# A change to a kernel

A Trainium2 kernel in raw Bass. Each change is traced through the code before it is run; then its result is given, and at the end why.

## The reference

~~~python
import numpy as np
import jax
import jax.numpy as jnp
def _softmax(x, axis=-1):
    return jax.nn.softmax(x, axis=axis)
def _gelu(x):
    return jax.nn.gelu(x, approximate=True)
def _silu(x):
    return jax.nn.silu(x)
def _sigmoid(x):
    return jax.nn.sigmoid(x)
def _layernorm(x, axis=-1, eps=1e-05):
    m = jnp.mean(x, axis=axis, keepdims=True)
    v = jnp.var(x, axis=axis, keepdims=True)
    return (x - m) / jnp.sqrt(v + eps)
def _scatter_add(tgt, idx, src, axis=0):
    return tgt.at[idx].add(src)
def _segment_sum(src, seg, n):
    return jax.ops.segment_sum(src, seg, n)
kernel_name = 'mk_gnn_resnorm_d1_gnn_r8_f0331b'
def setup_inputs(seed: int=0):
    np.random.seed(seed)
    _w = jnp.asarray
    def _rec_inputs():
        import jax
        import jax.numpy as jnp
        _gk = jax.random.key(seed)
        x = -0.0002117 + 1 * jax.random.normal(jax.random.fold_in(_gk, 1), (6250, 512), jnp.float32)
        _s = jax.random.randint(jax.random.fold_in(_gk, 2), (50000,), 0, 6250, jnp.int32)
        _d = jax.random.randint(jax.random.fold_in(_gk, 3), (50000,), 0, 6250, jnp.int32)
        _loop = jnp.arange(6250, dtype=jnp.int32)
        src = jnp.concatenate([_s, _d, _loop])
        dst = jnp.concatenate([_d, _s, _loop])
        _o = jnp.argsort(dst, stable=True)
        src = src[_o]
        dst = dst[_o]
        return (x, src, dst)
    x, src, dst = _rec_inputs()
    def _L0_gnn_setup():
        import jax, jax.numpy as jnp
        import numpy as np
        N, D = (6250, 512)
        E = 50000
        P_POW, M_SCALE, EPS = (2, 2, 1e-10)
        def _layer_norm(x, gamma, beta, eps=1e-05):
            mu = jnp.mean(x, axis=-1, keepdims=True)
            var = jnp.mean(jnp.square(x - mu), axis=-1, keepdims=True)
            return (x - mu) * jax.lax.rsqrt(var + eps) * gamma + beta
        def _former(Q, V):
            Q = jax.nn.relu(_layer_norm(Q, 1.0, 0.0))
            H = jnp.sum(Q, axis=1, keepdims=True) ** P_POW
            m = (jnp.max(H) - jnp.min(H)) * M_SCALE
            H = jnp.pi / (2.0 * m) * H
            cosQ = Q * jnp.cos(H)
            sinQ = Q * jnp.sin(H)
            out = cosQ @ (cosQ.T @ V) + sinQ @ (sinQ.T @ V)
            norm = cosQ @ jnp.sum(cosQ, axis=0)[:, None] + sinQ @ jnp.sum(sinQ, axis=0)[:, None] + EPS
            return out / norm
        def _gcn(x, edge_index, Wg, bg):
            loop = jnp.arange(N, dtype=edge_index.dtype)
            src = jnp.concatenate([edge_index[0], loop])
            dst = jnp.concatenate([edge_index[1], loop])
            deg = jax.ops.segment_sum(jnp.ones_like(src, dtype=x.dtype), dst, num_segments=N)
            dinv = jax.lax.rsqrt(jnp.maximum(deg, 1e-12))
            coef = (dinv[src] * dinv[dst])[:, None]
            xw = x @ Wg
            return jax.ops.segment_sum(xw[src] * coef, dst, num_segments=N) + bg
        key = jax.random.key(seed)
        ks = jax.random.split(key, 10)
        s = 1.0 / np.sqrt(D)
        return {'x': jax.random.normal(ks[0], (N, D), dtype=jnp.float32), 'edge_index': jax.random.randint(ks[1], (2, E), 0, N, dtype=jnp.int64), 'Wq': jax.random.uniform(ks[2], (D, D), jnp.float32, -s, s), 'bq': jax.random.uniform(ks[3], (D,), jnp.float32, -s, s), 'Wv': jax.random.uniform(ks[4], (D, D), jnp.float32, -s, s), 'bv': jax.random.uniform(ks[5], (D,), jnp.float32, -s, s), 'Wg': jax.random.uniform(ks[6], (D, D), jnp.float32, -s, s), 'bg': jax.random.uniform(ks[7], (D,), jnp.float32, -s, s), 'gamma': jnp.ones((D,), jnp.float32), 'beta': jnp.zeros((D,), jnp.float32)}
    _L0_gnn_all = _L0_gnn_setup()
    _L0_gnn_in = {k: v for k, v in _L0_gnn_all.items() if k in ('Wq', 'bq', 'Wv', 'bv', 'Wg', 'bg', 'gamma', 'beta')}
    del _L0_gnn_all
    return {'x': x, 'src': src, 'dst': dst, 'L0_gnn_Wq': _L0_gnn_in['Wq'], 'L0_gnn_bq': _L0_gnn_in['bq'], 'L0_gnn_Wv': _L0_gnn_in['Wv'], 'L0_gnn_bv': _L0_gnn_in['bv'], 'L0_gnn_Wg': _L0_gnn_in['Wg'], 'L0_gnn_bg': _L0_gnn_in['bg'], 'L0_gnn_gamma': _L0_gnn_in['gamma'], 'L0_gnn_beta': _L0_gnn_in['beta']}
def reference(x, src, dst, L0_gnn_Wq, L0_gnn_bq, L0_gnn_Wv, L0_gnn_bv, L0_gnn_Wg, L0_gnn_bg, L0_gnn_gamma, L0_gnn_beta):
    import jax
    import jax.numpy as jnp
    def _L0_gnn_ref(x, edge_index, Wq, bq, Wv, bv, Wg, bg, gamma, beta):
        import jax, jax.numpy as jnp
        import numpy as np
        N, D = (6250, 512)
        E = 50000
        P_POW, M_SCALE, EPS = (2, 2, 1e-10)
        def _layer_norm(x, gamma, beta, eps=1e-05):
            mu = jnp.mean(x, axis=-1, keepdims=True)
            var = jnp.mean(jnp.square(x - mu), axis=-1, keepdims=True)
            return (x - mu) * jax.lax.rsqrt(var + eps) * gamma + beta
        def _former(Q, V):
            Q = jax.nn.relu(_layer_norm(Q, 1.0, 0.0))
            H = jnp.sum(Q, axis=1, keepdims=True) ** P_POW
            m = (jnp.max(H) - jnp.min(H)) * M_SCALE
            H = jnp.pi / (2.0 * m) * H
            cosQ = Q * jnp.cos(H)
            sinQ = Q * jnp.sin(H)
            out = cosQ @ (cosQ.T @ V) + sinQ @ (sinQ.T @ V)
            norm = cosQ @ jnp.sum(cosQ, axis=0)[:, None] + sinQ @ jnp.sum(sinQ, axis=0)[:, None] + EPS
            return out / norm
        def _gcn(x, edge_index, Wg, bg):
            loop = jnp.arange(N, dtype=edge_index.dtype)
            src = jnp.concatenate([edge_index[0], loop])
            dst = jnp.concatenate([edge_index[1], loop])
            deg = jax.ops.segment_sum(jnp.ones_like(src, dtype=x.dtype), dst, num_segments=N)
            dinv = jax.lax.rsqrt(jnp.maximum(deg, 1e-12))
            coef = (dinv[src] * dinv[dst])[:, None]
            xw = x @ Wg
            return jax.ops.segment_sum(xw[src] * coef, dst, num_segments=N) + bg
        Q = jax.nn.relu(x @ Wq + bq)
        V = x @ Wv + bv
        out = _former(Q, V) + _gcn(x, edge_index, Wg, bg) + V
        out = _layer_norm(out, gamma, beta)
        out = jax.nn.relu(out)
        return out
    edge_index = jnp.stack([src, dst])
    x = _layernorm(x + _L0_gnn_ref(x, edge_index, L0_gnn_Wq, L0_gnn_bq, L0_gnn_Wv, L0_gnn_bv, L0_gnn_Wg, L0_gnn_bg, L0_gnn_gamma, L0_gnn_beta), axis=-1)
    return x
_drawn_inputs = setup_inputs
def setup_inputs(seed=0):
    import zlib
    import numpy as np
    out = dict(_drawn_inputs(seed))
    spreads = {'L0_gnn_gamma': (1.0, 0.2), 'L0_gnn_beta': (0.0, 0.1)}
    factors = {}
    for name, (base, spread) in spreads.items():
        noise = np.random.default_rng([zlib.crc32(name.encode()), seed]).standard_normal(out[name].shape)
        drawn = base * np.exp(spread * noise) if base else spread * noise
        out[name] = jnp.asarray(drawn.astype(out[name].dtype))
    for name, factor in factors.items():
        out[name] = (out[name] * factor).astype(out[name].dtype)
    return out
~~~

## The kernel

This version passes the check below. Parts that the changes do not touch are left out, as marked.

~~~python
from contextlib import ExitStack
import numpy as np
import concourse.bass as bass
from concourse import mybir
F32 = mybir.dt.float32
F32R = mybir.dt.float32r
F16 = mybir.dt.float16
BF16 = mybir.dt.bfloat16
I32 = mybir.dt.int32
U32 = mybir.dt.uint32
U16 = mybir.dt.uint16
ALU = mybir.AluOpType
ACT = mybir.ActivationFunctionType
AX = mybir.AxisListType
P = 128
LEAD = 18
# ... lines 17 to 28 left out
def build_layer(nc, x, src, dst, Wq, bq, Wv, bv, Wg, bg, gamma, beta, out):
    N, D = x.shape
    E = src.shape[0]
    B = D // P
    TILES = -(-N // P)
    FULL = N // P
    TAIL = N - FULL * P
    CHUNKS = -(-E // P)
    GROUPS = -(-CHUNKS // P)
    GROUP, STAIRS = 9, 4
    HOTS = GROUP - STAIRS
    HIST_TILES = -(-CHUNKS // (3 * GROUP))
    SCALED = HIST_TILES + 4
    PER_TILE = 18
# ... lines 43 to 49 stand in the diff
    LN_EPS = 1e-5
    NORM_EPS = 1e-10
# ... lines 52 to 54 left out
    STEPS = TILES * PER_TILE
# ... lines 56 to 71 left out
    with ctx:
        def sb(name, shape, dt):
            return ctx.enter_context(nc.sbuf_tensor(name, shape, dt))
# ... lines 75 to 81 left out
        pairs = sb("pairs", [P, PAIRS, PAIR], F32)
        operands = sb("operands", [P, 8, D], F32R)
        stage = sb("stage", [P, 6, D], F32)
        combine = sb("combine", [P, D], F32)
        bias = sb("bias", [P, 2, D], F32)
        extra_row = sb("extra_row", [P, PAIR], F32)
        extra_hot = sb("extra_hot", [P, P], BF16)
        extra_index = sb("extra_index", [P, 1], U32)
        extra_dst = sb("extra_dst", [P, 1], F32)
        src_cols = sb("src_cols", [P, COLS], U16)
        dst_cols = sb("dst_cols", [P, COLS], F32)
        index_slots = sb("index_slots", [P, 2 * PER_TILE], U32)
        one_hot = sb("one_hot", [P, HOT, P], BF16)
# ... lines 95 to 106 stand in the diff
        row_sum = sb("row_sum", [P, TILES], F32)
        schedule = sb("schedule", [1, 3 * TILES], I32)
# ... lines 109 to 114 left out
        small = sb("small", [P, 16], F32)
        first_node = sb("first_node", [P, TILES], F32)
# ... lines 117 to 130 stand in the diff
        bias_raw = nodes[:, 12 * D:13 * D]
        neg = nodes[:, 40 * D:40 * D + COLS]
        degrees = nodes[:, 42 * D:42 * D + P]
        late = 44 * D
        dst_f = nodes[:, late:late + COLS]
        dst_mod = nodes[:, late + COLS:late + 2 * COLS]
        misc = nodes[:, late + 2 * COLS:late + 2 * COLS + 600]
        undo = nodes[:, late + 2 * COLS + 600:late + 2 * COLS + 600 + P]
        chunk_id = misc[:, 0:GROUPS]
# ... lines 140 to 145 left out
        stair_edge = combine[:, 0:3 * HIST_TILES * STAIRS]
        dst_div = extra_row[:, :].bitcast(BF16)[:, 0:COLS]
# ... lines 148 to 155 left out
        iota_bf = sb("iota_bf", [P, P], BF16)
        zero_bf = sb("zero_bf", [P, P], BF16)
        UNIT_AT, STAIR_AT = 0, 64
        raws = [nodes[:, (32 + n * B) * D:(32 + (n + 1) * B) * D].rearrange("p (k n) -> p k n", n=D)
                for n in range(3)]
        g_hi, g_lo = (gathered[:, n * B * D:(n + 1) * B * D].rearrange("p (b d) -> p b d", d=D) for n in range(2))
        row_ring = [gathered[:, n * PAIR:(n + 1) * PAIR] for n in range(RING)]
        def halves(row):
            return row[:, 0:D // 2].bitcast(F16), row[:, D // 2:D].bitcast(F16)
        def scale_of(row):
            return row[:, D:D + 1]
        def pairs_until(t):
            return 0 if t < SCALED else min(t - 3, (7 * (t - SCALED + 1)) // 2) if t < TILES else TILES
# ... lines 169 to 180 stand in the diff
            return ap[:, t * w:(t + 1) * w] if isinstance(t, int) else ap[:, bass.ds(t * w, w)]
        def dram_rows(ap, t, r):
# ... lines 183 to 190 left out
        def column(ap, c):
            return ap[:, c:c + 1] if isinstance(c, int) else ap[:, bass.ds(c, 1)]
# ... lines 193 to 201 stand in the diff
            "q_kept", "angle_ready", "cos_sin_ready", "m_summed", "m_hi", "moment_ready",
            "moment_hi", "sums_kept", "sums_turned", "cs_rounded", "o_products", "o_hi", "o_norm_ready", "o_stats1", "o_squared1", "o_squared2",
            "o_final", "o_scaled2", "dve_chain", "edges_f", "ident_ready", "raw_split",
            "edges_turned", "edges_kept", "limits_ready", "limits_turned", "ranges_ready",
            "ranges_turned", "schedule_ready", "dst_staged", "bins_used", "bins_ready", "g_x_split",
# ... lines 207 to 210 left out
            "affine_linked", "o_factors_linked", "g_raw_loaded", "q_raw_loaded", "v_raw_loaded",
# ... lines 212 to 224 left out
        def wait_apart(eng, semaphore, value):
            value = eng.to_reg(value) if not isinstance(value, int) else value
            eng.wait_ge(s["setup_done"], 1)
            eng.wait_ge(semaphore, value)
# ... lines 229 to 255 left out
        def in_flight(begin, tiles, q):
            for t in range(tiles):
                if 0 <= q - begin(t) <= DRAIN:
# ... lines 259 to 275 stand in the diff
                    sp.wait_ge(s["degrees_summed"], 1)
                else:
                    sp.wait_ge(s["g_x_turned"], freed(t, 2 if t < WIDE + 2 else 4))
# ... lines 279 to 287 stand in the diff
            sp.dma_start(bias[:, 0, :], row(bq)).then_inc(s["bias_loaded"], 16)
            sp.dma_start(bias[:, 1, :], row(bv)).then_inc(s["bias_loaded"], 16)
            sp.dma_start(bias_raw, row(bg)).then_inc(s["bias_loaded"], 16)
            def xt_view(t):
                return dram_rows(turned_x, t, P).rearrange("p (l d) -> p l d", d=D)
            def xt_store(t):
                sp.wait_ge(s["g_x_split"], done(t))
                both = plain(operands[:, :, :]).rearrange("p (l n) d -> p l n d", l=2)[:, :, t % 4, :]
                sp.dma_start(xt_view(t), both).then_inc(xt_stored[t % 4], 16)
            def table_store(t):
                sp.wait_ge(s["pair_split"], t + 1)
                sp.dma_start(dram_rows(table, t, P), pairs[:, t % PAIRS, :]).then_inc(pair_stored[t % PAIRS], 16)
            def x_load(t, j):
                sp.wait_ge(s["q_summed"], done(nth(FULL - QV_RING + j)) if t < QV_RING else freed(nth(t), QV_RING))
                both = plain(operands[:, :, :]).rearrange("p (l n) d -> p l n d", l=2)[:, :, 1 + j, :]
                sp.dma_start(both, xt_view(t)).then_inc(x_loaded[j], 16)
# ... lines 304 to 314 left out
            for n in range(4):
                sp.wait_ge(xt_stored[n], 16 * len(range(n, QV_TILES, 4)))
# ... lines 317 to 320 left out
            for n in range(PAIRS):
                sp.wait_ge(pair_stored[n], 16 * len(range(n, TILES, PAIRS)))
            def own_load(seq):
                sp.wait_ge(s["own_added"], freed(seq, 1))
                sp.dma_start(own_rows, dram_rows(table, seq, P)).then_inc(s["own_loaded"], 16)
            def combine_load(seq):
                sp.wait_ge(s["combined_stored"], seq * 16)
                sp.dma_start(combine[:, :], dram_rows(values, seq, P)).then_inc(s["combine_loaded"], 16)
            def v_load(g, t):
                sp.wait_ge(s["m_split"], freed(g, 2))
                sp.dma_start(stage[:, g % 2, :], dram_rows(values, t, P)).then_inc(mv_loaded[g % 2], 16)
            def combined_load(n):
                sp.wait_ge(o_stored[n % 4], n // 4 * 16)
                sp.wait_ge(s["combined_stored"], n * 16 + 16)
                sp.dma_start(stage[:, 2 + n % 4, :], dram_rows(combined, n, P)).then_inc(oc_loaded[n % 4], 16)
            def out_x_load(n, r):
                sp.wait_ge(s["o_stats2"], freed(n, 2))
                sp.dma_start(stage[0:r, n % 2, :], dram_rows(x, n, r)).then_inc(ox_loaded[n % 2], 16)
            for q in range(-HEAD, STEPS):
# ... lines 340 to 342 left out
                if q >= 0 and k == 8:
                    sp.wait_ge(v_stored[v_slot(seq)], 16 * (v_stores_before(seq) + 1))
# ... lines 345 to 348 left out
                if q == ANGLES:
                    for t in (FULL - 1, FULL, QV_TILES - 3, QV_TILES - 2, QV_TILES - 1):
                        sp.wait_ge(v_stored[v_slot(t)], 16 * (v_stores_before(t) + 1))
                    sp.wait_ge(s["v_kept"], done(TILES - 1))
                    sp.wait_ge(s["q_biased"], done(TILES - 1))
                    sp.dma_start(bias[:, 1, :], row(bg)).then_inc(s["rows_bias_loaded"], 16)
                    sp.dma_start(bias[:, 0, :], row(gamma)).then_inc(s["rows_bias_loaded"], 16)
# ... lines 356 to 362 left out
                if q == OUT_AT:
                    sp.wait_ge(s["moment_split"], 8)
                    sp.dma_start(bias[:, 1, :], row(beta)).then_inc(s["rows_bias_loaded"], 16)
# ... lines 366 to 369 left out
                        out_x_load(n, rows_of(n))
            for n in range(4):
# ... lines 372 to 379 stand in the diff
            pool.affine_select(out=ident[:, :], in_=ident[:, :], compare_op=ALU.not_equal, fill=1.0, base=0,
                               pattern=[[-1, P]], channel_multiplier=1).then_inc(s["consts_set"], 1)
            pool.iota(node_id[:, :], pattern=[[1, P]], base=0, channel_multiplier=0,
                      allow_small_or_imprecise_dtypes=True)
            pool.iota(iota_bf[:, :], pattern=[[1, P]], base=0, channel_multiplier=0,
                      allow_small_or_imprecise_dtypes=True)
            pool.iota(chunk_id, pattern=[[P, GROUPS]], base=0, channel_multiplier=1,
                      allow_small_or_imprecise_dtypes=True)
            pool.iota(first_node[:, :], pattern=[[P, TILES]], base=0, channel_multiplier=0,
                      allow_small_or_imprecise_dtypes=True)
# ... lines 390 to 395 stand in the diff
                               pattern=[[-1, P]], channel_multiplier=1).then_inc(s["undo_ready"], 1)
            pool.wait_ge(s["undo_ready"], 2)
            pool.affine_select(out=undo, in_=undo, compare_op=ALU.not_equal, fill=-0.5, base=1,
                               pattern=[[-1, P]], channel_multiplier=1).then_inc(s["undo_ready"], 1)
            pool.wait_ge(s["undo_ready"], 3)
            pool.affine_select(out=undo[:, 0:1], in_=undo[:, 0:1], compare_op=ALU.not_equal, fill=0.5, base=1 - P,
                               pattern=[[-1, 1]], channel_multiplier=1).then_inc(s["undo_ready"], 1)
# ... lines 403 to 407 left out
            def lay_out(seq):
                first = pool.value_load(column(schedule, seq), min_val=0, max_val=CHUNKS - 1)
                surplus = surplus_of(pool, seq)
# ... lines 411 to 416 stand in the diff
                    .then_inc(s["chunk_indexed"], 1)
                return surplus
            def gather_tile(seq, surplus):
                at = seq % 2 * PER_TILE
                pool.wait_ge(s["chunk_indexed"], done(seq))
                following = None
                for k in range(PER_TILE):
# ... lines 424 to 427 left out
                    pool.indirect_dma_start(
                        out=plain(row_ring[k % RING]), out_offset=None, in_=table,
                        in_offset=bass.IndirectOffsetOnAxis(ap=index_slots[:, at + k:at + k + 1], axis=0)
                    ).then_inc(landed[k % RING], 16)
                with pool.If(surplus > 0):
                    first, end = surplus_range(pool, seq)
# ... lines 434 to 440 stand in the diff
                        pool.indirect_dma_start(
                            out=extra_row[:, :], out_offset=None, in_=table,
# ... lines 443 to 450 left out
        def _(act):
            for name in ("g_x_hi", "g_kept", "stairs_ready", "q_rect", "q_root",
                         "q_kept", "m_hi", "o_hi", "o_root1", "o_root2", "o_scaled2"):
                act.sem_inc(s[name], LEAD)
# ... lines 455 to 460 stand in the diff
                x_hi = operands[:, t % 4, :].rearrange("p (b c) -> p b c", c=P)[:, :, 0:r]
# ... lines 462 to 471 left out
            def square(n):
                act.wait_ge(s["g_kept"], done(n))
                act.wait_ge(s["squared"], n)
                act.activation(squares_out, tile_of(nodes, n), ACT.Square, accum_out=column(row_square, n))\
                    .then_inc(s["squared"], 1)
            def pair_hi(n):
                act.wait_ge(s["factors_ready"], factors_for(n))
                act.wait_ge(pair_stored[n % PAIRS], n // PAIRS * 16)
                act.activation(halves(pairs[:, n % PAIRS, :])[0], tile_of(nodes, n), ACT.Copy,
                               scale=column(row_factor, n)).then_inc(s["pair_hi"], 1)
            def stairs(b):
# ... lines 483 to 486 left out
                last.then_inc(s["stairs_ready"], 1)
# ... lines 488 to 498 left out
            def q_normalise(t):
                q, st = q_tile(t), stats[:, nth(t) % 3, :]
                act.wait_ge(s["q_scaled"], done(nth(t)))
                act.activation(q, q, ACT.Relu, scale=st[:, 3:4], bias=st[:, 4:5],
                               accum_out=column(row_sum, t)).then_inc(s["q_kept"], 1)
            def beside_g(u):
                if QV_TILES <= u - 1 < TILES:
                    v_store(u - 1)
                    q_rectify(u - 1)
                if QV_TILES <= u - 2 < TILES:
                    q_root(u - 2)
                if QV_TILES <= u - 3 < TILES:
                    q_normalise(u - 3)
            g_step(0, 0, P)
            g_step(1, 1, P)
            for t in range(0, TILES):
                if t == 0:
                    act.wait_ge(s["columns_ready"], 1)
# ... lines 517 to 527 left out
                if t == 12:
                    act.wait_ge(s["bias_summed"], 1)
# ... lines 530 to 532 left out
                if t == 36:
                    act.wait_ge(s["raw_split"], 1 + 2 * B)
# ... lines 535 to 548 left out
            def store_combined(seq):
                act.wait_ge(s["gcn_combined"], done(seq))
                act.dma_start(dram_rows(combined, seq, P), combine[:, 0:D]).then_inc(s["combined_stored"], 16)
# ... lines 552 to 564 left out
            def o_round(n, slot):
                act.wait_ge(s["o_turned"], done(n))
# ... lines 567 to 623 left out
        def _(dve):
            def linked(name, item, count):
                step = [0]
                def link(ins, apart=False):
                    step[0] += 1
                    ins.then_inc(s[name], 1)
                    if apart:
                        wait_apart(dve, s[name], item * count + step[0])
                    else:
                        dve.wait_ge(s[name], item * count + step[0])
                return link
            link = linked("dve_chain", 0, 0)
            for name in ("g_x_split", "bins_ready", "own_added", "gcn_combined",
                         "v_kept", "q_biased", "q_stats", "q_scaled", "m_split", "o_split", "o_norm_ready",
                         "o_stats1", "o_stats2", "o_final", "chunk_hot"):
# ... lines 639 to 673 stand in the diff
            down = lambda ap: ap.unsqueeze(2).to_broadcast(wide)
            def factors(a, b):
                square, scale, factor = row_square[:, a:b], row_scale[:, a:b], row_factor[:, a:b]
                dve.wait_ge(s["squared"], b)
                link(dve.tensor_tensor(square, square, dinv[:, a:b], ALU.mult))
                link(dve.tensor_tensor(square, square, dinv[:, a:b], ALU.mult))
                link(dve.tensor_scalar(scale.bitcast(I32), square.bitcast(I32), 24, 23,
                                       ALU.arith_shift_right, ALU.arith_shift_left))
                link(dve.tensor_scalar(scale, scale, 2.0 ** 50, 2.0 ** -60, ALU.mult, ALU.max))
                link(dve.reciprocal(factor, scale))
                dve.tensor_tensor(own_scale[:, a:b], scale, dinv[:, a:b], ALU.mult)
                dve.tensor_tensor(factor, factor, dinv[:, a:b], ALU.mult).then_inc(s["factors_ready"], 1)
            def pair_split(n):
                pair = pairs[:, n % PAIRS, :]
                hi, lo = halves(pair)
                dve.wait_ge(s["pair_hi"], n + 1)
# ... lines 690 to 695 stand in the diff
                if 3 <= t < 3 + 4 * B and t % 2:
                    n, b = 1 + (t - 3) // (2 * B), (t - 3) // 2 % B
                    dve.wait_ge(s["raw_rounded"], n + 1)
                    dve.tensor_tensor(weights[:, 2 * n - 1, b, :], raws[n][:, b, :], plain(weights[:, 2 * n - 2, b, :]),
                                      ALU.subtract).then_inc(s["raw_split"], 1)
                if t == HIST_TILES:
                    dve.wait_ge(s["degrees_summed"], 1)
                    dve.tensor_copy(degrees, banks[5][:, 0:P]).then_inc(s["degrees_flat"], 1)
                if t == HIST_TILES + 1:
                    dve.wait_ge(s["degrees_turned"], 1)
                    dve.tensor_scalar(dinv[:, :], banks[6][:, 0:TILES], 1.0, 1e-12, ALU.add, ALU.max)                        .then_inc(s["degrees_kept"], 1)
# ... lines 707 to 747 left out
                if t == 41:
                    link(dve.tensor_tensor(col[0:TILES, 1:2], col[0:TILES, 1:2], col[0:TILES, 2:3], ALU.max))
                    dve.tensor_tensor(col[0:TILES, 3:4], col[0:TILES, 1:2], col[0:TILES, 2:3], ALU.subtract)                        .then_inc(s["ranges_ready"], 1)
# ... lines 751 to 753 left out
                if t == 45:
                    dve.wait_ge(s["schedule_ready"], 1)
                    dve.sem_inc(s["setup_done"], 1)
# ... lines 757 to 766 left out
            def g_split(t, n, r):
# ... lines 768 to 771 left out
                dve.tensor_tensor(x_lo, turned, plain(x_hi), ALU.subtract).then_inc(s["g_x_split"], 1)
            def v_keep(t):
# ... lines 774 to 776 left out
                dve.tensor_tensor(stage[:, 3 + slot, :], banks[2 + t % QV_RING if t < QV_TILES else 5][:, :], bias[:, 1, :],
                                  ALU.add).then_inc(s["v_kept"], 1)
            def q_bias(t):
                dve.wait_ge(s["q_summed"], done(nth(t)))
                dve.tensor_tensor(q_tile(t), banks[5 + t % QV_RING if t < QV_TILES else 0][:, :], bias[:, 0, :],
                                  ALU.add).then_inc(s["q_biased"], 1)
# ... lines 783 to 788 left out
            def q_factors(t):
                st = stats[:, nth(t) % 3, :]
                link = linked("factors_linked", nth(t), 1)
                dve.wait_ge(s["q_root"], done(nth(t)))
# ... lines 793 to 802 stand in the diff
                    q_factors(u - 3)
            g_split(0, 0, P)
            g_split(1, 1, P)
# ... lines 806 to 811 stand in the diff
                    bins(3 * t + 1)
                    bins(3 * t + 2)
                beside_g(t)
                between_tiles(t)
            for n in range(pairs_until(TILES - 2), pairs_until(TILES - 1)):
                pair_split(n)
            for group in FACTOR_GROUPS:
                if group[2] == TILES:
# ... lines 820 to 843 stand in the diff
                dve.wait_ge(s["own_loaded"], seq * 16 + 16)
                link = linked("own_linked", seq, 1)
                hi, lo = halves(own_rows)
                link(dve.scalar_tensor_tensor(combine[:, :], hi, column(own_scale, seq), combine[:, :],
                                              ALU.mult, ALU.add))
                dve.scalar_tensor_tensor(combine[:, :], lo, column(own_scale, seq), combine[:, :],
                                         ALU.mult, ALU.add).then_inc(s["own_added"], 1)
            def extra_chunks(seq, surplus):
                with dve.If(surplus > 0):
                    with dve.Fori(0, surplus):
# ... lines 854 to 860 stand in the diff
                dve.wait_ge(s["own_added"], done(seq))
                dve.wait_ge(s["gcn_summed"], done(seq))
                dve.scalar_tensor_tensor(combine[:, :], gcn_banks[seq % 2][:, :], column(dinv, seq), combine[:, :],
                                         ALU.mult, ALU.add).then_inc(s["gcn_combined"], 1)
# ... lines 865 to 867 left out
            def spread_extremes():
                dve.wait_ge(s["q_kept"], done(TILES - 1))
                link(dve.tensor_tensor(h, row_sum[:, :], row_sum[:, :], ALU.mult))
# ... lines 871 to 873 left out
                dve.tensor_scalar(small[:, 1:2], small[:, 1:2], -1.0, None, ALU.mult).then_inc(s["spread_step"], 1)
            def scale_angles():
# ... lines 876 to 881 left out
                dve.tensor_scalar(small[0:1, 6:7], small[0:1, 5:6], PI, None, ALU.mult).then_inc(s["spread_step"], 1)
            def reduce_angles():
# ... lines 884 to 893 left out
                dve.tensor_scalar(pair[:, :, 0], turns, -1.0, HALF_PI, ALU.mult, ALU.add).then_inc(s["angle_ready"], 1)
            def split_angles():
                dve.wait_ge(s["cs_rounded"], 1)
                dve.tensor_tensor(both_parts[:, :], ident[0:4, 0:2], ident[0:4, 2:4], ALU.add)
                dve.tensor_tensor(cs[:, :, 2:4], pair, plain(cs[:, :, 0:2]), ALU.subtract).then_inc(s["cs_split"], 1)
            def m_split(sweep, t):
# ... lines 900 to 905 left out
                dve.scalar_tensor_tensor(v_lo, stage[:, slot, :], column(cos_sin, t * 2 + sweep),
                                         plain(v_hi), ALU.mult, ALU.subtract).then_inc(s["m_split"], 1)
            def moments(sweep):
# ... lines 909 to 918 left out
                else:
                    dve.wait_ge(s["moment_split"], 4)
                for b in range(B):
                    at = 2 * b + sweep
                    dve.scalar_tensor_tensor(stage[:, 2 + b, :], bias[:, 1, :], moment_sums[:, at:at + 1],
                                             banks[3 + b][:, :], ALU.mult, ALU.add).then_inc(s["moment_ready"], 1)
                for b in range(B):
                    dve.wait_ge(s["moment_hi"], 4 * sweep + b + 1)
                    dve.tensor_tensor(weights[:, 2 * sweep + 1, b, :], stage[:, 2 + b, :],
                                      plain(weights[:, 2 * sweep, b, :]), ALU.subtract)\
                        .then_inc(s["moment_split"], 1)
            def o_split(n, slot):
                dve.wait_ge(s["o_hi"], done(n))
                dve.tensor_tensor(operands[:, 2 * slot + 1, :], turned_banks[slot][:, :],
                                  plain(operands[:, 2 * slot, :]), ALU.subtract).then_inc(s["o_split"], 1)
            def o_norm(n, slot):
# ... lines 935 to 943 left out
                dve.tensor_scalar(st[:, 4:6], pair, st[:, 7:8], None, ALU.mult).then_inc(s["o_norm_ready"], 1)
# ... lines 945 to 1038 left out
        def _(pe):
            for name in ("g_x_turned", "g_summed", "bins_used", "chunk_summed", "gcn_summed",
                         "v_summed", "q_summed", "m_summed", "o_turned", "o_normed", "o_products"):
                pe.sem_inc(s[name], LEAD)
            pe.sem_inc(s["extra_summed"], LEAD)
            extras_done = pe.alloc_register("pe_extras")
            pe.reg_mov(extras_done, 0)
            def products(out_ap, pairs, start, stop):
                for n, ((a_hi, a_lo), (b_hi, b_lo)) in enumerate(pairs):
                    pe.matmul(out_ap, a_hi, b_hi, start=start and n == 0, stop=False, skip_group_check=True)
                    pe.matmul(out_ap, a_hi, b_lo, start=False, stop=False, skip_group_check=True)
                    last = pe.matmul(out_ap, a_lo, b_hi, start=False, stop=stop and n == len(pairs) - 1,
# ... lines 1051 to 1065 stand in the diff
                    pe.matmul(banks[6][:, 0:TILES], ident[:, :], degrees[:, UNIT_AT:UNIT_AT + TILES],
                              start=True, stop=False, skip_group_check=True)
                    pe.matmul(banks[6][:, 0:TILES], undo, degrees[:, STAIR_AT:STAIR_AT + TILES],
                              start=False, stop=True, skip_group_check=True).then_inc(s["degrees_turned"], 1)
                if t == 37:
                    pe.wait_ge(s["limits_ready"], 1)
                    pe.matmul(banks[6][0:TILES, 0:P], lim_lo, ident[:, :], start=True, stop=True)
                    pe.matmul(banks[6][0:TILES, P:2 * P], lim_hi, ident[:, :], start=True, stop=True)\
# ... lines 1074 to 1090 left out
            def bins(b):
                half = b % 2
                pe.wait_ge(s["bins_ready"], done(b))
                pe.wait_ge(s["stairs_ready"], done(b))
# ... lines 1095 to 1107 left out
            def qv_beside_g(t):
                if t == QV_TILES:
                    pe.wait_ge(s["raw_split"], 1 + 2 * B)
# ... lines 1111 to 1116 left out
            def g_tile(t, n, r):
# ... lines 1118 to 1127 left out
                if t < HIST_TILES:
                    bins(3 * t + 1)
                    bins(3 * t + 2)
                if t == HIST_TILES - 1:
                    pe.matmul(banks[5][:, 0:P], zero_bf[:, :], zero_bf[:, :], start=False, stop=True,
                              skip_group_check=True).then_inc(s["degrees_summed"], 1)
                between_tiles(t)
# ... lines 1135 to 1141 stand in the diff
                g_tile(t, t % 2, rows_of(t))
            def chunk(seq, k):
# ... lines 1144 to 1147 left out
                pe.matmul(gcn_banks[seq % 2][:, :], one_hot[:, k % HOT, :], hi, start=k == 0, stop=False,
                          skip_group_check=True)
                pe.matmul(gcn_banks[seq % 2][:, :], one_hot[:, k % HOT, :], lo, start=False, stop=False,
                          skip_group_check=True).then_inc(s["chunk_summed"], 1)
            def end_tile(seq, surplus):
                with pe.If(surplus > 0):
                    with pe.Fori(0, surplus):
                        had = pe.snap(extras_done)
                        pe.wait_ge(s["extra_ready"], had + 1)
# ... lines 1157 to 1236 left out
            def o_turn(n, slot):
                pe.wait_ge(s["o_split"], freed(n, 2))
                pe.wait_ge(s["o_norm_ready"], freed(n, 2))
                turn(turned_banks[slot], q_tile(n), P).then_inc(s["o_turned"], 1)
# ... lines 1241 to 1274 left out
            for q in range(-HEAD, STEPS + DRAIN):
# ... lines 1276 to 1294 left out
                if q == OUT_AT:
                    pe.wait_ge(s["moment_split"], 8)
# ... lines 1297 to 1321 left out
~~~

## The check

Each version is built for the chip and then run in the instruction-level simulator with its race detector on. The run must end, and the outputs must be finite and agree with the reference within bounds. A version can fail by a data race, a semaphore race, a deadlock, NaN or inf, wrong values, a read of memory that it has not written, or a refusal by the build. The simulator fills memory that was never written with NaN and refuses most reads of bytes that still belong to an earlier tile.

## Change 1, to the kernel above

~~~diff
--- before.py
+++ after.py
@@ -43,7 +43,7 @@
     RING = 9
     HOT = 6
     PAIRS = 4
-    EARLY_SQUARES = 16
+    EARLY_SQUARES = 8
     AHEAD = 12
     LAY_OUT = 11
     COLS = GROUPS * P
@@ -95,12 +95,13 @@
         ident = sb("ident", [P, P], F32)
         ident_r = sb("ident_r", [P, P], F32R)
         node_id = sb("node_id", [P, P], F32)
-        tile_nodes = sb("tile_nodes", [P, 2, P], F32)
+        squares_out = sb("squares_out", [P, D], BF16)[:, :]
         row_square = sb("row_square", [P, TILES], F32)
         row_scale = sb("row_scale", [P, TILES], F32)
         row_factor = sb("row_factor", [P, TILES], F32)
         own_scale = sb("own_scale", [P, TILES], F32)
         dst_slots = sb("dst_slots", [P, 2 * PER_TILE], F32)
+        dst_in_tile = sb("dst_in_tile", [P, 2 * PER_TILE], F32)
         zeros_r = sb("zeros_r", [P, P], F32R)
         dinv = sb("dinv", [P, TILES], F32)
         cos_sin = sb("cos_sin", [P, 2 * TILES], F32)
@@ -117,14 +118,14 @@
         ones = sb("ones", [1, P], F32)
         banks = [bank(f"bank{n}") for n in range(8)]
         gcn_banks = banks[0:2]
-        edge_banks = banks[6], banks[7], banks[0], banks[4]
+        edge_banks = banks[6], banks[7], banks[0], banks[6]
         sum_rows = stage[0:4, 2, :]
         turned_banks = banks[2], banks[7]
         ln_eps = small[:, 15:16]
         part = lambda n, w=COLS: nodes[:, n * COLS:n * COLS + w]
         dst_nat = part(0).bitcast(I32)
-        src_nat = part(1).bitcast(I32)
-        src_f = part(2)
+        src_nat = part(12).bitcast(I32)
+        src_f = part(13)
         dst_i = part(3).bitcast(I32)
         mod_i = part(4).bitcast(I32)
         div_i = part(5).bitcast(I32)
@@ -169,12 +170,11 @@
         def squares_until(t):
             if t < HIST_TILES:
                 return min(t + 1, EARLY_SQUARES)
-            return min(t + 1, EARLY_SQUARES + 2 * (t - HIST_TILES + 1))
-        FACTOR_GROUPS = [(0, 16, SCALED - 1), (16, 22, SCALED), (22, 28, SCALED + 3), (28, 34, SCALED + 6),
+            return min(t + 1, EARLY_SQUARES + 3 * (t - HIST_TILES + 1))
+        FACTOR_GROUPS = [(0, 14, SCALED - 1), (14, 22, SCALED + 1), (22, 28, SCALED + 3), (28, 34, SCALED + 6),
                          (34, 40, SCALED + 9), (40, 45, SCALED + 11), (45, TILES, TILES)]
         def factors_for(n):
             return 1 + sum(n >= b for a, b, t in FACTOR_GROUPS)
-        squares_out = tile_nodes[:, :, :].rearrange("p a n -> p (a n)").bitcast(BF16)
         def plain(ap):
             return ap.bitcast(F32)
         def tile_of(ap, t, w=D):
@@ -193,9 +193,9 @@
         s = {}
         for name in (
             "setup_done", "pads_set", "dst_loaded", "src_loaded", "bias_loaded", "g_x_turned",
-            "pair_hi", "pair_split", "factors_ready", "squared", "tile_ids", "own_added", "own_linked", "own_loaded", "combined_stored",
+            "pair_hi", "pair_split", "factors_ready", "squared", "dst_placed", "own_added", "own_linked", "own_loaded", "combined_stored",
             "combine_loaded", "m_split", "v_kept", "q_biased", "rows_bias_loaded",
-            "moment_split", "o_turned", "consts_set", "columns_ready", "undo_ready", "stairs_ready", "bias_summed", "degrees_flat", "degrees_turned", "chunk_indexed", "extra_indexed",
+            "moment_split", "o_turned", "consts_set", "columns_ready", "undo_ready", "stairs_ready", "bias_summed", "degrees_flat", "degrees_turned", "chunk_indexed", "extra_indexed", "extra_staged",
             "chunk_summed", "extra_landed", "extra_summed", "raw_rounded",
             "g_summed", "g_x_hi", "g_kept", "degrees_kept", "root_taken",
             "gcn_combined", "q_summed", "q_rect", "q_stats", "q_root", "q_scaled",
@@ -259,17 +259,20 @@
                     yield t, q - begin(t)
         @block.sync
         def _(sp):
+            whole, left = (GROUPS - 1) * P, E // P - (GROUPS - 1) * P
+            def edge_views(nat):
+                return nat.rearrange("p (g e) -> p g e", e=P)
+            def full_groups(ap, nat, arrived):
+                sp.dma_start(edge_views(nat)[:, 0:GROUPS - 1, :],
+                             ap[0:whole * P].rearrange("(g p e) -> p g e", p=P, e=P)).then_inc(arrived, 16)
+            def last_group(ap, nat, arrived):
+                sp.dma_start(edge_views(nat)[0:left, GROUPS - 1, :],
+                             ap[whole * P:(whole + left) * P].rearrange("(p e) -> p e", e=P)).then_inc(arrived, 16)
+                sp.dma_start(edge_views(nat)[left:left + 1, GROUPS - 1, 0:E - E // P * P],
+                             ap[E // P * P:E].rearrange("(p e) -> p e", p=1)).then_inc(arrived, 16)
+            full_groups(dst, dst_nat, s["dst_loaded"])
             sp.wait_ge(s["pads_set"], 1)
-            for ap, nat, arrived in ((dst, dst_nat, s["dst_loaded"]), (src, src_nat, s["src_loaded"])):
-                view = nat.rearrange("p (g e) -> p g e", e=P)
-                whole = (GROUPS - 1) * P
-                left = E // P - whole
-                sp.dma_start(view[:, 0:GROUPS - 1, :],
-                             ap[0:whole * P].rearrange("(g p e) -> p g e", p=P, e=P)).then_inc(arrived, 16)
-                sp.dma_start(view[0:left, GROUPS - 1, :],
-                             ap[whole * P:(whole + left) * P].rearrange("(p e) -> p e", e=P)).then_inc(arrived, 16)
-                sp.dma_start(view[left:left + 1, GROUPS - 1, 0:E - E // P * P],
-                             ap[E // P * P:E].rearrange("(p e) -> p e", p=1)).then_inc(arrived, 16)
+            last_group(dst, dst_nat, s["dst_loaded"])
             def g_load(t):
                 r, n = rows_of(t), x_slot(t)
                 if t in (WIDE + 2, WIDE + 3):
@@ -279,9 +282,10 @@
                 sp.dma_start(stage[0:r, n, :], dram_rows(x, t, r)).then_inc(g_x_loaded[n], 16)
             def raw_load(raw, weight, arrived):
                 sp.dma_start(raw, weight.rearrange("(k p) n -> p k n", p=P)).then_inc(s[arrived], 16)
-            raw_load(raws[0], Wg, "g_raw_loaded")
             g_load(0)
             g_load(1)
+            full_groups(src, src_nat, s["src_loaded"])
+            last_group(src, src_nat, s["src_loaded"])
             raw_load(raws[1], Wq, "q_raw_loaded")
             raw_load(raws[2], Wv, "v_raw_loaded")
             row = lambda v: v.rearrange("(a n) -> a n", a=1).to_broadcast([P, D])
@@ -372,8 +376,9 @@
                 sp.wait_ge(o_stored[n], 16 * len(range(n, TILES, 4)))
         @block.gpsimd
         def _(pool):
-            pool.memset(dst_nat, -1)
-            pool.memset(src_nat, 0).then_inc(s["pads_set"], 1)
+            whole = (GROUPS - 1) * P
+            pool.memset(dst_nat[:, whole:COLS], -1)
+            pool.memset(src_nat[:, whole:COLS], 0).then_inc(s["pads_set"], 1)
             pool.memset(nodes[:, FULL * D:], 0.0)
             pool.memset(ident[:, :], 0.0).then_inc(s["consts_set"], 1)
             pool.wait_ge(s["consts_set"], 1)
@@ -390,6 +395,7 @@
             pool.memset(zero_bf[:, :], 0.0).then_inc(s["consts_set"], 1)
             pool.sem_inc(s["chunk_indexed"], LEAD)
             pool.sem_inc(s["extra_indexed"], LEAD)
+            pool.sem_inc(s["extra_staged"], LEAD)
             pool.memset(undo, 0.0).then_inc(s["undo_ready"], 1)
             pool.wait_ge(s["undo_ready"], 1)
             pool.affine_select(out=undo, in_=undo, compare_op=ALU.not_equal, fill=0.5, base=0,
@@ -411,6 +417,7 @@
                 at = seq % 2 * PER_TILE
                 if seq >= 2:
                     pool.wait_ge(s["chunk_hot"], done(chunk_number(seq - 2, PER_TILE - 1)))
+                    pool.wait_ge(s["dst_placed"], seq - 1)
                 pool.tensor_copy(dst_slots[:, at:at + PER_TILE], dst_cols[:, bass.ds(first, PER_TILE)])\
                     .then_inc(s["dst_staged"], 1)
                 pool.tensor_copy(index_slots[:, at:at + PER_TILE], src_cols[:, bass.ds(first, PER_TILE)])\
@@ -434,7 +441,9 @@
                     with pool.Fori(first + PER_TILE, end) as c:
                         had = pool.snap(extras_done)
                         wait_apart(pool, s["extra_summed"], had + LEAD)
-                        pool.tensor_copy(extra_dst[:, :], column(dst_cols, c))
+                        pool.tensor_copy(extra_dst[:, :], column(dst_cols, c)).then_inc(s["extra_staged"], 1)
+                        wait_apart(pool, s["extra_staged"], had + (1 + LEAD))
+                        pool.tensor_scalar(extra_dst[:, :], extra_dst[:, :], float(seq * P), None, ALU.subtract)
                         pool.tensor_copy(extra_index[:, :], column(src_cols, c))\
                             .then_inc(s["extra_indexed"], 1)
                         wait_apart(pool, s["extra_indexed"], had + (1 + LEAD))
@@ -455,6 +464,7 @@
             def round_weight(n, name, hi):
                 act.wait_ge(s[name], 16)
                 act.copy(hi, raws[n]).then_inc(s["raw_rounded"], 1)
+            act.dma_start(raws[0], Wg.rearrange("(k p) n -> p k n", p=P)).then_inc(s["g_raw_loaded"], 16)
             round_weight(0, "g_raw_loaded", g_hi)
             def g_step(t, n, r):
                 turned = banks[1 + n][:, :].rearrange("p (b c) -> p b c", c=P)[:, :, 0:r]
@@ -639,35 +649,32 @@
                 dve.sem_inc(s[name], LEAD)
             extras_done = dve.alloc_register("dve_extras")
             dve.reg_mov(extras_done, 0)
-            dve.wait_ge(s["consts_set"], 3)
-            dve.wait_ge(s["dst_loaded"], 48)
-            dve.wait_ge(s["src_loaded"], 48)
-            dve.tensor_copy(dst_f, dst_nat).then_inc(s["edges_f"], 1)
-            dve.tensor_copy(src_f, src_nat).then_inc(s["edges_f"], 1)
-            dve.tensor_copy(ident_r[:, :], ident[:, :]).then_inc(s["ident_ready"], 1)
             dve.memset(plain(zeros_r[:, :]), 0.0).then_inc(s["ident_ready"], 1)
             dve.memset(ln_eps, LN_EPS)
             dve.memset(ones[:, :], 1.0).then_inc(s["ident_ready"], 1)
-            for n, ap in enumerate((dst_cols, src_cols)):
+            dve.memset(row_sum[:, :], 0.0)
+            dve.wait_ge(s["consts_set"], 3)
+            dve.tensor_copy(ident_r[:, :], ident[:, :]).then_inc(s["ident_ready"], 1)
+            dve.wait_ge(s["dst_loaded"], 48)
+            dve.tensor_copy(dst_f, dst_nat).then_inc(s["edges_f"], 1)
+            dve.wait_ge(s["raw_rounded"], 1)
+            dve.tensor_tensor(g_lo, raws[0], plain(g_hi), ALU.subtract).then_inc(s["raw_split"], 1)
+            def keep_columns(n, ap):
                 dve.wait_ge(s["edges_turned"], 2 * n + 1)
                 dve.tensor_copy(ap[:, 0:B * P], edge_banks[2 * n][:, :]).then_inc(s["edges_kept"], 1)
                 dve.wait_ge(s["edges_turned"], 2 * n + 2)
                 dve.tensor_copy(ap[:, B * P:COLS], edge_banks[2 * n + 1][:, 0:COLS - B * P]).then_inc(s["edges_kept"], 1)
-                if n == 0:
-                    dve.wait_ge(s["edges_kept"], 2)
-                    link(dve.tensor_copy(dst_i, dst_cols[:, :]))
-                    link(dve.tensor_scalar(mod_i, dst_i, P - 1, None, ALU.bitwise_and))
-                    link(dve.tensor_scalar(div_i, dst_i, 7, None, ALU.arith_shift_right))
-                    link(dve.tensor_copy(dst_mod, mod_i))
-                    link(dve.tensor_copy(dst_div, div_i))
-                    link(dve.tensor_scalar(stair_edge.rearrange("p (b c) -> p b c", c=STAIRS),
-                                           dst_mod[:, 0:3 * HIST_TILES * GROUP]
-                                           .rearrange("p (b c) -> p b c", c=GROUP)[:, :, HOTS:GROUP],
-                                           -1.0, 0.5, ALU.mult, ALU.add))
-            dve.wait_ge(s["edges_kept"], 4)
-            dve.memset(row_sum[:, :], 0.0).then_inc(s["columns_ready"], 1)
-            dve.wait_ge(s["raw_rounded"], 1)
-            dve.tensor_tensor(g_lo, raws[0], plain(g_hi), ALU.subtract).then_inc(s["raw_split"], 1)
+            keep_columns(0, dst_cols)
+            dve.wait_ge(s["edges_kept"], 2)
+            link(dve.tensor_copy(dst_i, dst_cols[:, :]))
+            link(dve.tensor_scalar(mod_i, dst_i, P - 1, None, ALU.bitwise_and))
+            link(dve.tensor_scalar(div_i, dst_i, 7, None, ALU.arith_shift_right))
+            link(dve.tensor_copy(dst_mod, mod_i))
+            link(dve.tensor_copy(dst_div, div_i))
+            dve.tensor_scalar(stair_edge.rearrange("p (b c) -> p b c", c=STAIRS),
+                              dst_mod[:, 0:3 * HIST_TILES * GROUP].rearrange("p (b c) -> p b c", c=GROUP)[:, :, HOTS:GROUP],
+                              -1.0, 0.5, ALU.mult, ALU.add).then_inc(s["columns_ready"], 1)
+            dve.wait_ge(s["columns_ready"], 1)
             nat = dst_f.rearrange("p (g e) -> p g e", e=P)
             wide = [P, TILES, GROUPS]
             across = lambda ap: ap.unsqueeze(1).to_broadcast(wide)
@@ -690,6 +697,11 @@
                 dve.scalar_tensor_tensor(lo, tile_of(nodes, n), column(row_factor, n), hi, ALU.mult, ALU.subtract)
                 dve.tensor_copy(scale_of(pair), column(row_scale, n)).then_inc(s["pair_split"], 1)
             def between_tiles(t):
+                if t == 6:
+                    dve.wait_ge(s["src_loaded"], 48)
+                    dve.tensor_copy(src_f, src_nat).then_inc(s["edges_f"], 1)
+                if t == 8:
+                    keep_columns(1, src_cols)
                 if t == 1:
                     dve.wait_ge(s["bias_loaded"], 48)
                     dve.tensor_tensor(bias[:, 1, :], bias[:, 1, :], bias_raw, ALU.add).then_inc(s["bias_summed"], 1)
@@ -793,10 +805,11 @@
                 link(dve.reciprocal(st[:, 3:4], st[:, 2:3]))
                 dve.scalar_tensor_tensor(st[:, 4:5], st[:, 0:1], -1.0, st[:, 3:4],
                                          ALU.mult, ALU.mult).then_inc(s["q_scaled"], 1)
-            def beside_g(u):
+            def keep_beside_g(u):
                 if QV_TILES <= u - 1 < TILES:
                     v_keep(u - 1)
                     q_bias(u - 1)
+            def beside_g(u):
                 if QV_TILES <= u - 2 < TILES:
                     q_variance(u - 2)
                 if QV_TILES <= u - 3 < TILES:
@@ -806,6 +819,7 @@
             for t in range(0, TILES):
                 if t < HIST_TILES:
                     bins(3 * t)
+                keep_beside_g(t)
                 if t + 2 < TILES:
                     g_split(t + 2, t % 2, rows_of(t + 2))
                 if t < HIST_TILES:
@@ -820,24 +834,27 @@
                     factors(*group[0:2])
             for n in range(pairs_until(TILES - 1), TILES):
                 pair_split(n)
+            keep_beside_g(TILES)
             for u in (TILES, TILES + 1, TILES + 2):
                 beside_g(u)
-            def number_nodes(seq):
-                dve.tensor_scalar(tile_nodes[:, seq % 2, :], node_id[:, :], float(seq * P), None, ALU.add)\
-                    .then_inc(s["tile_ids"], 1)
-            number_nodes(0)
+            def place_in_tile(seq):
+                at = seq % 2 * PER_TILE
+                dve.wait_ge(s["dst_staged"], seq + 1)
+                dve.tensor_scalar(dst_in_tile[:, at:at + PER_TILE], dst_slots[:, at:at + PER_TILE], float(seq * P), None,
+                                  ALU.subtract).then_inc(s["dst_placed"], 1)
             def chunk(seq, k):
                 n = chunk_number(seq, k)
                 row = plain(row_ring[k % RING])
                 if k == 0:
-                    dve.wait_ge(s["dst_staged"], seq + 1)
-                    dve.wait_ge(s["tile_ids"], seq + 1)
+                    if seq == 0:
+                        place_in_tile(0)
+                    dve.wait_ge(s["dst_placed"], seq + 1)
                 if k == PER_TILE - 1 and seq + 1 < TILES:
-                    number_nodes(seq + 1)
+                    place_in_tile(seq + 1)
                 dve.wait_ge(landed[k % RING], seq * (16 * PER_TILE // RING) + 16 * (k // RING + 1))
                 dve.wait_ge(s["chunk_summed"], freed(n, HOT))
-                dve.tensor_scalar(one_hot[:, k % HOT, :], tile_nodes[:, seq % 2, :],
-                                  column(dst_slots, seq % 2 * PER_TILE + k), scale_of(row), ALU.is_equal, ALU.mult)\
+                dve.tensor_scalar(one_hot[:, k % HOT, :], iota_bf[:, :],
+                                  column(dst_in_tile, seq % 2 * PER_TILE + k), scale_of(row), ALU.is_equal, ALU.mult)\
                     .then_inc(s["chunk_hot"], 1)
             def add_own(seq):
                 dve.wait_ge(s["combine_loaded"], seq * 16 + 16)
@@ -854,7 +871,7 @@
                         had = dve.snap(extras_done)
                         dve.wait_ge(s["extra_summed"], had + LEAD)
                         dve.wait_ge(s["extra_landed"], had * 16 + 16)
-                        dve.tensor_scalar(extra_hot[:, :], tile_nodes[:, seq % 2, :], extra_dst[:, 0:1],
+                        dve.tensor_scalar(extra_hot[:, :], iota_bf[:, :], extra_dst[:, 0:1],
                                           scale_of(extra_row), ALU.is_equal, ALU.mult).then_inc(s["extra_ready"], 1)
                         dve.reg_add(extras_done, extras_done, 1)
             def combine_tile(seq):
@@ -1051,15 +1068,19 @@
                                      skip_group_check=True)
                 return last
             pe.wait_ge(s["consts_set"], 3)
-            pe.wait_ge(s["edges_f"], 2)
-            for n, source in enumerate((dst_f, src_f)):
+            pe.wait_ge(s["edges_f"], 1)
+            def turn_edges(n, source):
                 for g in range(GROUPS):
                     last = pe.transpose(edge_banks[2 * n + g // B][:, g % B * P:(g % B + 1) * P],
                                         source[:, g * P:(g + 1) * P], ident[:, :])
                     if g in (B - 1, GROUPS - 1):
                         last.then_inc(s["edges_turned"], 1)
+            turn_edges(0, dst_f)
             pe.wait_ge(s["ident_ready"], 3)
             def between_tiles(t):
+                if t == 7:
+                    pe.wait_ge(s["edges_f"], 2)
+                    turn_edges(1, src_f)
                 if t == HIST_TILES + 1:
                     pe.wait_ge(s["degrees_flat"], 1)
                     pe.wait_ge(s["undo_ready"], 4)
@@ -1135,7 +1156,7 @@
             g_turn(0)
             g_turn(1)
             pe.wait_ge(s["raw_split"], 1)
-            pe.wait_ge(s["edges_kept"], 4)
+            pe.wait_ge(s["edges_kept"], 2)
             pe.matmul(banks[5][:, 0:P], zero_bf[:, :], zero_bf[:, :], start=True, stop=False,
                       skip_group_check=True)
             for t in range(0, TILES):
~~~

### Trace

1. The hunks in order.
 - `EARLY_SQUARES` drops to 8.
 - `tile_nodes` (2·128·4 = 1024 B) goes. `squares_out` (512·2 = 1024 B) and `dst_in_tile` (36·4 = 144 B) come.
 - `edge_banks[3]` moves from bank 4 to bank 6. `src_nat` and `src_f` move to parts 12 and 13.
 - `squares_until` and two `FACTOR_GROUPS` entries change.
 - Semaphore `tile_ids` becomes `dst_placed`; `extra_staged` is new.
 - sync loads dst's full groups before `pads_set`, src after `g_load(1)`, and no longer Wg.
 - gpsimd pads only the last group, waits on `dst_placed`, and subtracts from `extra_dst`.
 - act loads Wg.
 - DVE setup is reordered. The src columns move to t = 6 and 8. `v_keep`/`q_bias` move ahead of `g_split`. One-hots compare `iota_bf` with `dst_in_tile`.
 - PE turns src at t = 7 and waits `edges_kept` 2.

2. Sizes: E = 106250, CHUNKS = 831, GROUPS = 7, COLS = 896, TILES = 49, HIST_TILES = 31, SCALED = 35. SBUF grows by about 144 B, before padding.

3. Pads. `whole` = 768 and `left` = 830 − 768 = 62. The early dst DMA writes columns 0:768 and the memset writes 768:896. Does the unwaited DMA meet the memset? The column ranges are disjoint. The last group (rows 0:62, then row 62 columns 0:10) follows `sp.wait_ge(s["pads_set"], 1)`. The three dst DMAs add 48 and DVE waits for all 48, so partial counts cannot satisfy it. src has the same three, all after the pad wait. Every byte of both arrays is written.

4. The new place of src. Part 12 is nodes elements 10752..11648 and part 13 is 11648..12544, so tiles 21 to 24 at 512 each. `bias_raw` is 6144..6656, the raws start at 16384 and `late` at 22528, so none overlaps. Can act's kept tiles 21 to 24 overwrite `src_nat` or `src_f` too soon? DVE converts at t = 6 after `src_loaded` 48 and increments `edges_f` to 2. PE waits for that at t = 7 and transposes, and tile 21's products come later on PE. The Trainium skill's TensorE page says matmuls complete in program order, so the tile sum act takes for tile 21 follows those reads.

5. Early tiles. Act's first kept tile waits `columns_ready`, now on the `stair_edge` operation. The links before it wait out `dst_i`, `mod_i`, `div_i`, `dst_mod` and `dst_div`, and `dst_f` was copied before the transposes that fed `edges_turned`. So parts 0, 3, 4 and 5 are finished with. DVE itself waits `columns_ready` 1, replacing the lost link. The `row_sum` memset lost its own increment, but act writes `row_sum` only after `q_scaled`, which later DVE instructions raise. This closes.

6. Banks. dst uses banks 6 and 7; src uses banks 0 (groups 0..3) and 6 (groups 4..6, columns 0:384). Could PE overwrite bank 6 before DVE has copied dst? PE waits `edges_kept` 2 before the tile loop, and t = 7 comes after. The next printed user of bank 6 is t = 32, behind `degrees_flat`, which DVE raises at t = 31, after its reads at t = 8. Bank 0's printed users are q beyond `QV_TILES` and gcn, both late. `g_step` reads banks 1 and 2, and the histogram holds bank 5. The output bank of `g_tile` is in left-out lines.

7. Deadlock around t = 6 to 8. PE at 7 needs DVE's t = 6, which needs turns up to tile 8 and bins up to 18; PE at 6 and before gives these. DVE at 8 waits `edges_turned` 3 and 4, given at PE t = 7. src's DMA waits only on pads and the first two stage slots. No cycle appears.

8. Wg on act's queue. `raws[0]` at 16384..18432 has no earlier writer. Act waits `g_raw_loaded` 16 before rounding. DVE then waits `raw_rounded` 1, which act can reach without DVE, and `raw_split` still reaches 1 first from `g_lo`.

9. Squares. `squares_until` gives 8 at t = 30, 11 at 31, 20 at 34, 26 at 36, 32 at 38, 41 at 41 and 45 at 44. The groups need 14 at 34, 22 at 36, 28 at 38, 34 at 41, 40 at 44, 45 at 46 and 49 at 49, so enough squares exist each time. Pairs: `pairs_until` is 3 at 35, 14 at 38, 17 at 39 and 24 at 41. Pair 14 falls to act near t = 39 and needs group two from DVE's t = 36. Pair 22 falls near 41 and needs group three from 38. No new wait points forward in a circle on the printed lines; act's own loop calls are left out.

10. `keep_beside_g(t)` asks for tile t − 1 of v and q before `g_split(t + 2)`. Can PE's products for t − 1 need that split? Of the splits, PE's tile t − 1 needs those up to t − 1, handled by DVE by iteration t − 1; the turn of t + 1 in it is PE's own work. The order v, q, variance is kept, and `keep_beside_g(TILES)` covers tile 48.

11. `dst_in_tile`. At seq 0, k 0, DVE waits `dst_staged` 1, subtracts 0, raises `dst_placed` to 1 and waits for it. At k = 17 it places seq + 1 into the other half, whose last readers were chunks of seq − 1, which DVE's waits on `chunk_summed` since then cover. At seq 24 it waits `dst_staged` 26; at seq 48 the guard skips it. Is `dst_staged` reachable there? `LAY_OUT` is 11 and `following` is set within the k loop, so layout appears to precede gather 17; the exact lines are left out. Pool's reuse at seq waits `dst_placed` seq − 1, exactly the placement of seq − 2, the last reader of that half of `dst_slots`.

12. Values and legality. `iota_bf` holds 0..127, exact in BF16, and the comparison is done in FP32. Both pointer scalars are FP32, as the Trainium skill's VectorE page requires one dtype for the two. Tile 48 compares dst − 6144; the pad −1 goes negative and matches nothing.

13. Extras. Pool copies `extra_dst`, increments `extra_staged`, waits had + 19, then subtracts in place. That wait covers the skill's warning about consecutive Pool instructions. LEAD = 18 is pre-added to the semaphore. DVE reads after `extra_landed`, whose DMA follows `extra_indexed`, incremented by the Pool copy after the subtract. `seq` is a Python integer, so `float(seq * P)` is valid. One more register wait is used per loop; register totals cannot be formed.

14. No fault follows from the printed lines. The riskiest new access is `src_f` inside live node tiles 22 to 24 with bank 6 reused; `edges_f` 2 at PE's t = 7 and `edges_kept` 2 before the loop close it. The remaining risk is in the left-out bank, register and call-order lines. The forecast is a pass.

Verdict before the run: it passes the check (chance of passing: 82 in 100).

### Result

The version passed the check. It also gave the right result on a Trainium2 chip.

## Why change 1 passed

A near version produced NaN or inf:

~~~text
NonfiniteError: pairs has 32768 nonfinite elements, 50%
~~~

From that version to this one:

~~~diff
--- before.py
+++ after.py
@@ -125,6 +125,6 @@
         part = lambda n, w=COLS: nodes[:, n * COLS:n * COLS + w]
         dst_nat = part(0).bitcast(I32)
-        src_nat = part(1).bitcast(I32)
-        src_f = part(2)
+        src_nat = part(12).bitcast(I32)
+        src_f = part(13)
         dst_i = part(3).bitcast(I32)
         mod_i = part(4).bitcast(I32)
~~~

The easiest place to break is where the src arrays lie now that src is converted at `t == 6` on DVE. `src_nat = part(12)` and `src_f = part(13)` cover `nodes` elements 10752 to 12544, which are tiles 21 to 24. By then only early tiles are kept. PE reads `src_f` at `t == 7` after `pe.wait_ge(s["edges_f"], 2)`, well before tile 21's products.

The near version left them in parts 1 and 2, elements 896 to 2688, which are tiles 1 to 5. Those tiles have been kept, or are being kept, when the late `dve.tensor_copy(src_f, src_nat)` runs. `src_f` starts at 1792, so it covers the last 256 of tile 3's 512 columns. 128 × 256 = 32768 is exactly the message's count and 50% of a 128 × 512 half. Likely `pair_hi` scaled those foreign values, large beside the row's true ones, out of fp16 range. The message names only `pairs`.

In the passing kernel before the change, parts 1 and 2 were safe because src was converted, turned and kept before `columns_ready`, which act awaits at its tile 0. The deciding rule comes from the code: scratch inside `nodes` must be dead before the tile there is kept.

The trace in hindsight. Step 4 decided it: it placed the moved arrays in tiles 21 to 24 and set the transposes at `t == 7` ahead of tile 21. It did not ask what parts 1 and 2 would have done. Steps 5, 6, 7, 9, 10 and 11 leaned partly on left-out lines: act's keep, `g_tile`, act's call order, and the place of `lay_out`. The pass settles the doubts about deadlock, space and registers for the build and simulator; the chip run, also right, shows no harm there.

To carry over. When a setup step is moved into the main loop, check that its scratch inside a result buffer still lies in tiles that are written only after the scratch's last read.
